# A change to a kernel

A Trainium2 kernel in raw Bass for eight cores. Each change is traced through the code before it is run; then its result is given, and at the end why.

## The inputs

From the reference program:

~~~python
kernel_name = 'mk_audio_tower_d2_tok_audfeat512_r4_4fab04'
~~~

The reference program's inputs, by name, type and shape, before any split over the cores:

~~~text
x: float32 [4, 750, 128]
L0_tok_W_z: float32 [128, 128, 2]
L0_tok_b_z: float32 [128]
L0_tok_W_f: float32 [128, 128, 2]
L0_tok_b_f: float32 [128]
L0_tok_W_o: float32 [128, 128, 2]
L0_tok_b_o: float32 [128]
L0_attn_Wqk: float32 [128, 256]
L0_attn_bqk: float32 [256]
L0_attn_Wv: float32 [128, 128]
L0_attn_bv: float32 [128]
L0_attn_Wo: float32 [128, 128]
L0_attn_bo: float32 [128]
L0_attn_rotations: float32 [8, 4, 16]
L0_ffn_router_w: float32 [128, 4]
L0_ffn_router_b: float32 [4]
L0_ffn_enc_w1: float32 [4, 128, 256]
L0_ffn_enc_b1: float32 [4, 256]
L0_ffn_enc_w2: float32 [4, 256, 256]
L0_ffn_enc_b2: float32 [4, 256]
L0_ffn_enc_g: float32 [4, 256]
L0_ffn_enc_beta: float32 [4, 256]
L0_ffn_attn_in_w: float32 [4, 256, 768]
L0_ffn_attn_in_b: float32 [4, 768]
L0_ffn_attn_out_w: float32 [4, 256, 256]
L0_ffn_attn_out_b: float32 [4, 256]
L0_ffn_lstm_wi_f: float32 [4, 256, 1024]
L0_ffn_lstm_wh_f: float32 [4, 256, 1024]
L0_ffn_lstm_b_f: float32 [4, 1024]
L0_ffn_lstm_wi_b: float32 [4, 256, 1024]
L0_ffn_lstm_wh_b: float32 [4, 256, 1024]
L0_ffn_lstm_b_b: float32 [4, 1024]
L0_ffn_sig_w1: float32 [4, 512, 256]
L0_ffn_sig_b1: float32 [4, 256]
L0_ffn_sig_w2: float32 [4, 256, 256]
L0_ffn_sig_b2: float32 [4, 256]
L0_ffn_tan_w1: float32 [4, 512, 256]
L0_ffn_tan_b1: float32 [4, 256]
L0_ffn_tan_w2: float32 [4, 256, 256]
L0_ffn_tan_b2: float32 [4, 256]
L0_ffn_dec_w1: float32 [4, 256, 256]
L0_ffn_dec_b1: float32 [4, 256]
L0_ffn_dec_w2: float32 [4, 256, 128]
L0_ffn_dec_b2: float32 [4, 128]
L0_ffn_dec_g: float32 [4, 128]
L0_ffn_dec_beta: float32 [4, 128]
L1_attn_W_Q: float32 [128, 128]
L1_attn_W_K: float32 [128, 128]
L1_attn_W_V: float32 [128, 128]
L1_ffn_pos_w: float32 [128, 1, 3]
L1_ffn_pos_b: float32 [128]
L1_ffn_qkv_w: float32 [384, 128]
L1_ffn_qkv_b: float32 [384]
L1_ffn_wo_w: float32 [128, 128]
L1_ffn_wo_b: float32 [128]
~~~

## The kernel

This version passes the check below. Parts that the changes do not touch are left out, as marked.

~~~python
from contextlib import ExitStack
import concourse.bass as bass
from concourse import mybir
ALU = mybir.AluOpType
ACT = mybir.ActivationFunctionType
F32 = mybir.dt.float32
F16 = mybir.dt.float16
BF16 = mybir.dt.bfloat16
AX = mybir.AxisListType.X
P = 128
B, T, E = 1, 749, 4
D_EXPERT = 2 * P
BANK = 512
HD = 16
# ... lines 15 to 24 left out
QUAD = 4
TILES = -(-T // P)
Q_TILES = -(-TH // P)
Q_START = [min(P * t, TH - P) for t in range(Q_TILES)]
K_SIZE = [min(P, T - P * t) for t in range(TILES)]
HALF = 3 * P
Q_PARTS = (0, 0, 0, 1, 1, 2)
K_PARTS = (0, 1, 2, 0, 1, 0)
STACK = HD * len(Q_PARTS)
HROWS = 2 * HD
TP = TILES * P
# ... lines 36 to 38 left out
S = 107
# ... lines 40 to 55 left out
def stage_tok(nc, x, w_tok, b_tok, h_out):
    with ExitStack() as ctx:
        sems = []
        ctx.callback(end_stage, nc, sems)
        sb = lambda n, shape, dt=F32: ctx.enter_context(nc.sbuf_tensor(f"tok_{n}", shape, dt))
        def sem(n):
            sems.append(nc.alloc_semaphore(f"tok_{n}"))
            return sems[-1]
# ... lines 64 to 112 left out
        def _(dve):
            for b in range(B):
# ... lines 115 to 120 left out
                nc.vector.tensor_tensor_scan(cell[:, k], gate[:, k, 1], inp[:, k], 0.0, ALU.mult, ALU.add).then_inc(step, 1)
# ... lines 122 to 125 left out
def stage_norm(nc, name, h_in, n_out, o_in=None, sum_in=None, w_o=None, cols=None, h_out=None, conv=False, pick=None,
               n_half=None, h_half=None):
    with ExitStack() as ctx:
        sems = []
        ctx.callback(end_stage, nc, sems)
        sb = lambda n, shape, dt=F32: ctx.enter_context(nc.sbuf_tensor(f"{name}_{n}", shape, dt))
        def sem(n):
            sems.append(nc.alloc_semaphore(f"{name}_{n}"))
            return sems[-1]
        norm = n_out is not None
        whole = conv or not norm
        pieces = ((0, h_in.shape[-1]),) if whole else ((0, TH), (T - TH, T))
# ... lines 138 to 142 left out
        col_sb = sb("cols", [P, 5])
# ... lines 144 to 155 left out
        v_ps = ctx.enter_context(nc.psum_tensor(f"{name}_v_ps", [P, 2 * BANK], F32))
# ... lines 157 to 161 left out
        loaded = [sem(f"loaded{b}") for b in range(N)]
# ... lines 163 to 181 left out
        def _(sp):
            if cols is not None:
                sp.dma_start(col_sb[:], cols).then_inc(w_loaded, 16)
# ... lines 185 to 188 left out
            for b, (lo, hi) in enumerate(pieces):
                sp.dma_start(h_sb[:, b], h_in[:, 0, lo:hi]).then_inc(loaded[b], 16)
                if o_in is not None:
                    sp.dma_start(o_sb[:, b], o_in[0][:, lo:hi]).then_inc(loaded[b], 16)
                    sp.dma_start(sum_sb[:, b], sum_in[0][:, lo:hi]).then_inc(loaded[b], 16)
# ... lines 194 to 205 left out
            if pick is not None:
                for n, (dst, src) in enumerate(((n_half, own[:, 0]), (h_half, own[:, 1]))):
                    sp.wait_ge(own_done, 2 * n + 2)
                    sp.dma_start(dst, src).then_inc(own_stored, 16)
                sp.wait_ge(own_stored, 32)
        @block.tensor
        def _(pe):
# ... lines 213 to 219 left out
            def mean(b):
# ... lines 221 to 226 left out
                else:
                    pe.wait_ge(loaded[b], LOADS)
# ... lines 229 to 233 left out
            def variance(b):
# ... lines 235 to 237 left out
                for lo, hi in COLUMNS:
                    mm = nc.tensor.matmul(v_ps[:, lo:hi], avg[:], sq[:, b, lo:hi], start=True, stop=True)
# ... lines 240 to 249 left out
        def _(act):
# ... lines 251 to 257 left out
            for b in range(N if norm else 0):
# ... lines 259 to 261 left out
                nc.scalar.activation(r_sb[:, b], v_ps[:, 0:width], ACT.Sqrt, bias=eps_sb[:]).then_inc(root_done, 1)
        @block.vector
        def _(dve):
# ... lines 265 to 269 left out
            if cols is not None:
                dve.wait_ge(w_loaded, W_LOADS)
            def share(b):
                dve.wait_ge(loaded[b], LOADS)
# ... lines 274 to 276 left out
            def differ(b):
                k = b
                if o_in is not None:
                    dve.wait_ge(o_mm, b + 1)
                    dve.wait_ge(loaded[b], LOADS)
                    nc.vector.scalar_tensor_tensor(h_sb[:, b], o_ps[k][:, 0:width], col_sb[:, 0:1], h_sb[:, b],
                                                   ALU.add, ALU.add).then_inc(h_done, 1)
# ... lines 284 to 289 left out
            for b in range(N):
# ... lines 291 to 302 left out
                if conv:
                    dve.wait_ge(n_done, b + 1)
                    nc.vector.tensor_scalar(y_sb[:, k], n_sb[:, k, 0:width], col_sb[:, 2:3], col_sb[:, 1:2],
                                            ALU.mult, ALU.add).then_inc(conv_step, 1)
                    for tap in (1, 2):
                        dve.wait_ge(conv_step, 3 * b + tap)
                        nc.vector.scalar_tensor_tensor(y_sb[:, k], n_sb[:, k, tap:width + tap], col_sb[:, 2 + tap:3 + tap],
                                                       y_sb[:, k], ALU.mult, ALU.add).then_inc(conv_step, 1)
                    dve.wait_ge(conv_step, 3 * b + 3)
                    nc.vector.tensor_tensor(y_sb[:, k], n_sb[:, k, 1:width + 1], y_sb[:, k], ALU.add).then_inc(ready, 1)
            if pick is not None:
                dve.wait_ge(pick_loaded, 16)
                dve.wait_ge(ready, N)
                for n, whole in enumerate((y_sb[:, 0], h_sb[:, 0])):
                    nc.vector.tensor_scalar(own[:, n], whole[:, 0:TH], pick_sb[:, 0:1], None, ALU.mult).then_inc(own_done, 1)
# ... lines 318 to 324 stand in the diff
    G = heads // 4
    TT = [(lo, min(lo + P, T)) for lo in range(0, T, P)]
    NT = len(TT)
    QK = 2 * MC
    with ExitStack() as ctx:
        sems = []
        ctx.callback(end_stage, nc, sems)
        sb = lambda n, shape, dt=F32: ctx.enter_context(nc.sbuf_tensor(f"{name}_{n}", shape, dt))
        def sem(n):
            sems.append(nc.alloc_semaphore(f"{name}_{n}"))
            return sems[-1]
        w_sb = sb("w", [P, experts, KC, 3 * F])
        col_sb = sb("cols", [P, experts, 2 * MC])
        vb_sb = sb("vb", [P, experts, F])
        s_sb = sb("s", [P, 2, KC, T])
        q_sb = sb("q", [P, TH])
# ... lines 341 to 347 stand in the diff
        s_loaded = [sem(f"s_loaded{k}") for k in range(2)]
        qk_mm = sem("qk_mm")
        whole_done = sem("whole_done")
        part_done = [sem(f"part{p}_done") for p in range(3)]
        rest_done = sem("rest_done")
        part_stored = [sem(f"part_stored{m}") for m in range(QK)]
# ... lines 354 to 360 stand in the diff
        def width(m):
            return TH if q_src is not None and m < MC else T
        def put_source(sp, e):
            sp.dma_start(s_sb[:, e % 2], src[e].rearrange("k p b t -> p k (b t)")).then_inc(s_loaded[e % 2], 16)
        @block.sync
        def _(sp):
            put_source(sp, 0)
            if q_src is not None:
                sp.dma_start(q_sb[:], q_src).then_inc(s_loaded[0], 16)
            for e in range(experts):
                sp.dma_start(w_sb[:, e], w_qkv[e].rearrange("(k p) n -> p k n", p=P)).then_inc(w_loaded[e], 16)
                sp.dma_start(col_sb[:, e], cols[e]).then_inc(w_loaded[e], 16)
                sp.dma_start(vb_sb[:, e], v_bias[e:e + 1].partition_broadcast(P)).then_inc(w_loaded[e], 16)
                if e == 0 and experts > 1:
                    put_source(sp, 1)
            for e in range(experts):
                u = G * e
                for m in range(max(QK + 1, NT)):
                    if m < NT:
# ... lines 380 to 387 stand in the diff
                        g = 2 * (qk % MC)
                        sp.wait_ge(part_done[2], QK * e + qk + 1)
                        for half in range(2):
                            sp.dma_start(dst[u + g + half].rearrange("s r t -> r s t"),
                                         part[half * 64:half * 64 + 64, qk, :, 0:width(qk)]).then_inc(part_stored[qk], 16)
                if e + 2 < experts:
                    put_source(sp, e + 2)
                if early is not None and 1 <= e <= early.first and G * e > early.put:
                    for m in range(QK):
                        sp.wait_ge(part_stored[m], 32 * e + 1)
                    for m in range(NT):
                        sp.wait_ge(v_stored[m], 16 * len(rows_of(TT[m][1] - TT[m][0])) * e + 1)
                    early.put_unit(sp, early.put, early.put)
                    early.put += 1
            for m in range(QK):
                sp.wait_ge(part_stored[m], 32 * JOBS + 1)
            for m in range(NT):
                sp.wait_ge(v_stored[m], 16 * len(rows_of(TT[m][1] - TT[m][0])) * JOBS + 1)
        @block.tensor
        def _(pe):
            for job in range(JOBS):
                e = n = job
                pe.wait_ge(w_loaded[e], 48)
                pe.wait_ge(s_loaded[n % 2], 32 if q_src is not None else 16 * (n // 2 + 1))
                for m in range(max(QK, NT)):
# ... lines 413 to 422 left out
                    if m < NT:
# ... lines 424 to 428 left out
                        for c in range(KC):
                            mm = nc.tensor.matmul(v_ps[m % 2][0:hi - lo, 0:F], s_sb[:, n % 2, c, lo:hi],
                                                  w_sb[:, e, c, 2 * F:3 * F], start=(c == 0), stop=(c == KC - 1))
                        mm.then_inc(v_mm, 1)
        @block.scalar
        def _(act):
            for job in range(JOBS):
                for m in range(QK):
                    count = QK * job + m + 1
                    k = m % 2
                    act.wait_ge(whole_done, count + 1)
                    act.wait_ge(part_stored[m], job * 32 + 1)
                    nc.scalar.activation(part[:, m, 0, 0:width(m)], whole[:, k, 0:width(m)], ACT.Copy).then_inc(part_done[0], 1)
                    act.wait_ge(rest_done, count)
# ... lines 443 to 450 stand in the diff
                def last_part(m):
                    k = m % 2
                    dve.wait_ge(part_done[1], QK * job + m + 1)
                    nc.vector.tensor_tensor(part[:, m, 2, 0:width(m)], rest[:, k, 0:width(m)], part[:, m, 1, 0:width(m)], ALU.subtract
                                            ).then_inc(part_done[2], 1)
                for m in range(max(QK, NT)):
                    if m < QK:
                        k = m % 2
                        dve.wait_ge(qk_mm, QK * job + m + 1)
                        nc.vector.tensor_scalar(whole[:, k, 0:width(m)], qk_ps[k][:, 0:width(m)], col_sb[:, e, m:m + 1],
                                                scale if m < MC else 1.0, ALU.add, ALU.mult).then_inc(whole_done, 1)
                    if m < NT:
# ... lines 463 to 471 stand in the diff
                    if m < QK:
                        dve.wait_ge(part_done[0], QK * job + m + 1)
                        nc.vector.tensor_tensor(rest[:, k, 0:width(m)], whole[:, k, 0:width(m)], part[:, m, 0, 0:width(m)], ALU.subtract).then_inc(rest_done, 1)
def stage_encode(nc, n_in, w1, w2, cols, e_out):
    D = D_EXPERT
    with ExitStack() as ctx:
        sems = []
        ctx.callback(end_stage, nc, sems)
        sb = lambda n, shape, dt=F32: ctx.enter_context(nc.sbuf_tensor(f"enc_{n}", shape, dt))
        def sem(n):
            sems.append(nc.alloc_semaphore(f"enc_{n}"))
            return sems[-1]
        w1_sb = sb("w1", [P, E, D])
        w2_sb = sb("w2", [P, E, 2, D])
        col_sb = sb("cols", [P, E, 8])
# ... lines 487 to 507 left out
        def _(sp):
            sp.dma_start(n_sb[:, 0], n_in[:, 0]).then_inc(n_loaded[0], 16)
            for e in range(E):
                sp.dma_start(w1_sb[:, e], w1[e]).then_inc(w_loaded[e], 16)
                sp.dma_start(w2_sb[:, e], w2[e].rearrange("(k p) n -> p k n", p=P)).then_inc(w_loaded[e], 16)
                sp.dma_start(col_sb[:, e], cols[e]).then_inc(w_loaded[e], 16)
# ... lines 514 to 568 left out
        def _(act):
# ... lines 570 to 575 left out
            def scaled(e):
                for m in range(2):
                    act.wait_ge(y_done, e * 2 + m + 1)
                    act.wait_ge(stored[e % 2], 16 * (e // 2))
                    nc.scalar.activation(h_sb[:, e % 2, m], x_sb[:, e % 2, m], ACT.Identity, bias=col_sb[:, e % E, 6 + m:7 + m],
                                         scale=col_sb[:, e % E, 4 + m:5 + m]).then_inc(h_done, 1)
# ... lines 582 to 621 left out
def stage_lstm_inputs(nc, o_in, sum_in, w_o, w_i, cols, xw, wh, w_mv, half_scale, w_inv):
# ... lines 623 to 625 left out
    with ExitStack() as ctx:
        sems = []
        ctx.callback(end_stage, nc, sems)
        sb = lambda n, shape, dt=F32: ctx.enter_context(nc.sbuf_tensor(f"xw_{n}", shape, dt))
        def sem(n):
            sems.append(nc.alloc_semaphore(f"xw_{n}"))
            return sems[-1]
        wo_sb = sb("wo", [P, E, 2, D])
        wi_sb = sb("wi", [P, E, 2, 2, 4 * D])
        col_sb = sb("cols", [P, E, 18])
# ... lines 636 to 643 left out
        scale = sb("scale", [P, 2 * E])
# ... lines 645 to 662 left out
        def parts(n):
            d, e = divmod(n, E)
            pairs = w_mv[:, d, e].rearrange("p k j w x -> p (k j) w x")
            return raw[:, n % RAW].rearrange("p (y x) -> p y x", x=GATE_COLS * 32), pairs[:, :, 0], pairs[:, :, 1]
        def put_o(sp, i, e):
            for c in range(2):
                for dst, src in ((o_sb, o_in), (sum_sb, sum_in)):
                    lo, hi = XW_CHUNKS[i]
                    sp.dma_start(dst[:, e % 2, c, 0:hi - lo], src[e, 0].rearrange("(c p) t -> c p t", p=P)[c][:, lo:hi]
                                 ).then_inc(o_loaded[e % 2], 16)
        @block.sync
        def _(sp):
            for e in range(E):
                sp.dma_start(col_sb[:, e], cols[e]).then_inc(cols_loaded, 16)
# ... lines 677 to 701 left out
        def _(pe):
            for i in range(trips):
# ... lines 704 to 715 left out
                for e in range(E):
                    job = i * E + e
                    for n in range(16):
                        d, m = divmod(n, 8)
# ... lines 720 to 731 left out
        def put_x(eng, i, e, n):
            d, m = divmod(n, 8)
# ... lines 734 to 758 left out
        def _(act):
            act.wait_ge(twice_done, 1)
            for i in range(trips):
# ... lines 762 to 771 left out
                for e in range(E):
                    for n in range(16):
                        out, src, bias, scale = put_x(act, i, e, n)
                        nc.scalar.activation(out, src, ACT.Identity, bias=bias, scale=scale).then_inc(x_out, 1)
# ... lines 776 to 778 left out
                        if n == 12 and 2 <= job < N + 2:
                            act.wait_ge(scaled, 3 * (job - 1))
                            whole, high, _ = parts(job - 2)
                            nc.scalar.activation(high, whole, ACT.Copy).then_inc(hi_done, 1)
        @block.vector
        def _(dve):
# ... lines 785 to 790 left out
            def scales(n):
                d, e = divmod(n, E)
                base = SCALE_STEPS * n
                own, inv = scale[:, n:n + 1], w_inv[:, n:n + 1]
# ... lines 795 to 807 left out
            def low_parts(n):
                src, hi, lo = parts(n)
                dve.wait_ge(hi_done, n + 1)
                dve.wait_ge(scaled, 3 * n + 3)
                nc.vector.tensor_tensor(lo, src, hi, ALU.subtract).then_inc(lo_done, 1)
# ... lines 813 to 831 left out
def stage_decode(nc, hist, spare, w_inv, n_in, h_in, w_s1, w_s2, w_t1, w_t2, w_d1, w_d2, w_r, cols, h_out):
    D = D_EXPERT
    S1, S2, T1, T2, D1, D2, GG, BETA, RB = 0, 2, 4, 6, 8, 10, 11, 12, 13
    with ExitStack() as ctx:
        sems = []
        ctx.callback(end_stage, nc, sems)
        sb = lambda n, shape, dt=F32: ctx.enter_context(nc.sbuf_tensor(f"dec_{n}", shape, dt))
        def sem(n):
            sems.append(nc.alloc_semaphore(f"dec_{n}"))
            return sems[-1]
# ... lines 842 to 846 left out
        col_sb = sb("cols", [P, E, 14])
# ... lines 848 to 889 left out
        def _(sp):
            for e in range(E):
                sp.dma_start(col_sb[:, e], cols[e]).then_inc(cols_loaded, 16)
            sp.dma_start(wr_sb[:], w_r).then_inc(cols_loaded, 16)
            sp.dma_start(n_sb[:, 0:width(0)], n_in[:, 0, 0:width(0)]).then_inc(n_loaded, 16)
            for e in range(E):
                for dst, src in ((s1, w_s1), (t1, w_t1)):
                    sp.dma_start(dst[:, e], src[e].rearrange("(k p) n -> p k n", p=P)).then_inc(first_loaded[e], 16)
                for dst, src in ((s2, w_s2), (t2, w_t2), (d1, w_d1), (d2, w_d2)):
                    sp.dma_start(dst[:, e], src[e].rearrange("(k p) n -> p k n", p=P)).then_inc(w_loaded[e], 16)
# ... lines 900 to 1058 left out
        def _(dve):
# ... lines 1060 to 1074 left out
            def tail(i, e):
# ... lines 1076 to 1084 left out
                nc.vector.tensor_scalar(x, x, col_sb[:, e % E, GG:GG + 1], col_sb[:, e % E, BETA:BETA + 1], ALU.mult, ALU.add
# ... lines 1086 to 1091 left out
                if e:
                    nc.vector.tensor_tensor(acc[:, 0:wide], acc[:, 0:wide], x, ALU.add).then_inc(fin, 1)
                else:
                    nc.vector.memset(top[:, 0, 0:1], 0.0).then_inc(fin, 1)
            def finish(i):
# ... lines 1097 to 1099 left out
                nc.vector.tensor_tensor(h_sb[:, 0:wide], h_sb[:, 0:wide], acc[:, 0:wide], ALU.add).then_inc(ready, 1)
            def trip(i, first_trip):
# ... lines 1102 to 1107 left out
                for e in range(E):
                    dve.wait_ge(log_mm, i * E + e + 2)
                    nc.vector.tensor_scalar(log[:, e, 0:wide], u_ps[e][:, 0:wide], col_sb[:, e, RB:RB + 1], None, ALU.add
# ... lines 1111 to 1125 left out
                for k in range(2):
                    nc.vector.tensor_tensor(top[:, k, 0:wide], log[:, 2 * k, 0:wide], log[:, 2 * k + 1, 0:wide], ALU.add).then_inc(soft, 1)
                dve.wait_ge(soft, at + 9)
                nc.vector.tensor_tensor(top[:, 0, 0:wide], top[:, 0, 0:wide], top[:, 1, 0:wide], ALU.add).then_inc(soft, 1)
# ... lines 1130 to 1134 left out
                for e in range(E):
# ... lines 1136 to 1144 left out
                    for m in range(2):
                        dve.wait_ge(d_mm, job * 2 + m + 2)
                        dve.wait_ge(y_mm, job + 1)
                        nc.vector.tensor_scalar(dh[:, m, 0:wide], d_ps[m][:, 0:wide], col_sb[:, e, D1 + m:D1 + m + 1], 0.0, ALU.add, ALU.max
# ... lines 1149 to 1152 left out
                    nc.vector.tensor_scalar(x_sb[:, e % 2, 0:wide], y_ps[:, 0:wide], col_sb[:, e, D2:D2 + 1], None, ALU.add
# ... lines 1154 to 1159 left out
def stage_retention(nc, n_in, h_in, w_q, w_k, w_v, decay, h_out):
    TT = [(lo, min(lo + P, T)) for lo in range(0, T, P)]
    NT = len(TT)
    OFF = P * (NT - 1)
    with ExitStack() as ctx:
        sems = []
        ctx.callback(end_stage, nc, sems)
        sb = lambda n, shape, dt=F32: ctx.enter_context(nc.sbuf_tensor(f"ret_{n}", shape, dt))
        def sem(n):
            sems.append(nc.alloc_semaphore(f"ret_{n}"))
            return sems[-1]
# ... lines 1171 to 1175 left out
        v_sb = sb("v", [P, NT, P])
# ... lines 1177 to 1181 left out
        v_ps = [ctx.enter_context(nc.psum_tensor(f"ret_v_ps{k}", [P, BANK], F32)) for k in range(2)]
        w_loaded = sem("w_loaded")
        loaded = [sem(f"loaded{b}") for b in range(B)]
        qk_mm, qk_out, v_mm, v_out = sem("qk_mm"), sem("qk_out"), sem("v_mm"), sem("v_out")
# ... lines 1186 to 1189 left out
        def _(sp):
# ... lines 1191 to 1193 left out
            for b in range(B):
                sp.dma_start(n_sb[:, b], n_in[:, b]).then_inc(loaded[b], 16)
                sp.dma_start(h_sb[:, b], h_in[:, b]).then_inc(loaded[b], 16)
# ... lines 1197 to 1201 left out
        def _(pe):
            pe.wait_ge(w_loaded, 64)
            for b in range(B):
                pe.wait_ge(loaded[b], 32)
# ... lines 1206 to 1211 left out
                for c, (lo, hi) in enumerate(TT):
                    if NT * b + c >= 2:
                        pe.wait_ge(v_out, NT * b + c - 1)
                    nc.tensor.matmul(v_ps[c % 2][0:hi - lo, 0:P], n_sb[:, b, lo:hi], w_sb[:, 2], start=True, stop=True
# ... lines 1216 to 1226 left out
                pe.wait_ge(v_out, NT * b + NT)
                if b:
                    pe.wait_ge(ready, b)
                for c in range(NT):
# ... lines 1231 to 1234 left out
                    for lo, hi in COLS_OF:
                        mm = nc.tensor.matmul(o_ps[:, lo:hi], v_sb[0:k1 - k0, c], a_sb[0:k1 - k0, c % 2, lo:hi],
# ... lines 1237 to 1250 left out
        def _(dve):
            for b in range(B):
                for c, (lo, hi) in enumerate(TT):
# ... lines 1254 to 1256 left out
                    nc.vector.tensor_copy(v_sb[0:hi - lo, c], v_ps[c % 2][0:hi - lo, 0:P]).then_inc(v_out, 1)
# ... lines 1258 to 1266 left out
                for c in range(NT):
                    if c + 1 < NT:
                        weighted(c + 1)
                    k0, k1 = TT[c]
                    dve.wait_ge(sg_done, NT * b + c + 1)
                    if NT * b + c >= 2:
                        dve.wait_ge(o_mm, NT * b + c - 1)
                    nc.vector.tensor_tensor(a_sb[0:k1 - k0, c % 2], sd[0:k1 - k0, c % 2], sg[0:k1 - k0, c % 2], ALU.mult
# ... lines 1275 to 1283 stand in the diff
        sb = lambda n, shape, dt=F32: stack.enter_context(nc.sbuf_tensor(f"{name}_{n}", shape, dt))
        self.q_sb = sb("q", [self.rows, self.ahead, QUAD, TP], BF16)
        self.k_sb = sb("k", [self.rows, self.ahead, QUAD, T], BF16)
        self.v_sb = sb("v", [P, self.ahead, TILES, P])
        self.loaded = [nc.alloc_semaphore(f"{name}_loaded{k}") for k in range(self.ahead)]
    def put_unit(self, sp, k, u):
        for (parts, src), dst in zip(self.parts, (self.q_sb, self.k_sb)):
            for slot, part in enumerate(parts):
# ... lines 1292 to 1301 stand in the diff
        ctx.callback(end_stage, nc, sems)
        sb = lambda n, shape, dt=F32: ctx.enter_context(nc.sbuf_tensor(f"{name}_{n}", shape, dt))
        def sem(n):
            sems.append(nc.alloc_semaphore(f"{name}_{n}"))
            return sems[-1]
        ROWS, AHEAD = early.rows, early.ahead
        q_sb, k_sb, v_sb, loaded = early.q_sb, early.k_sb, early.v_sb, early.loaded
        sems.extend(loaded)
        probT = sb("probT", [P, 3, QUAD, T])
        negmax = sb("negmax", [P, QUAD * TILES])
# ... lines 1312 to 1316 left out
        N = QUAD * TILES
# ... lines 1318 to 1321 left out
        ones_done = sem("ones_done")
# ... lines 1323 to 1332 left out
        LOADS = 16 * (2 * len(Q_PARTS) + 2)
        def put_sums(sp, k, u):
            for h in range(QUAD):
                for row, out in ((HROWS * h, o_out), (HROWS * h + HD, sum_out)):
                    sp.dma_start(out[u:u + 1, h * HD:(h + 1) * HD].rearrange("o r t -> (o r) t"),
                                 u_sb[row:row + HD, k]).then_inc(stored[k], 16)
        STORES = 16 * 2 * QUAD
        def put_rows(sp, k):
            for block32 in range(4):
                for part in range(MAX_PARTS):
                    sp.dma_start(q_sb[STACK + part:STACK + part + 1, k].rearrange("p h (t x) -> p (h t) x", t=TILES)
# ... lines 1344 to 1347 left out
        trips = units // AHEAD
# ... lines 1349 to 1359 left out
        def _(sp):
            for k in range(early.put, early.first):
                early.put_unit(sp, k, k)
            sp.wait_ge(turned, 1)
            put_rows(sp, 0)
            def unit(i, k, first, last):
                u = AHEAD * i + k
                before = not (first and k == 0)
                if before:
                    sp.wait_ge(summed, len(PARTS) * TILES * u)
                if (not last or k == 0) and u + AHEAD - 1 >= early.first:
                    early.put_unit(sp, (k + AHEAD - 1) % AHEAD, u + AHEAD - 1)
# ... lines 1372 to 1378 left out
            sp.wait_ge(u_copied, 2 * units)
            put_sums(sp, (units - 1) % 2, units - 1)
            for k in range(2):
                sp.wait_ge(stored[k], STORES * (units // 2))
        def max_job(k, n, last):
            ahead_units, tile = divmod(n + LEAD, N)
# ... lines 1385 to 1387 left out
        def logits(pe, k, n, where):
            h, t = divmod(n, TILES)
            for lo, hi in COLS_OF:
                mm = nc.tensor.matmul(where[0:K_SIZE[t], lo:hi], q_sb[0:STACK, k, h, P * t:P * t + K_SIZE[t]],
                                      k_sb[0:STACK, k, h, lo:hi], start=True, stop=True)
            mm.then_inc(logit_ready, 1)
        @block.tensor
        def _(pe):
            for a in range(LEAD):
                if a % N == 0:
                    pe.wait_ge(loaded[a // N], LOADS)
                if a >= 3:
# ... lines 1400 to 1412 stand in the diff
            def unit(i, k, first, last):
                u = AHEAD * i + k
                g0 = N * u
                for n in range(N):
                    c, h = divmod(n, QUAD)
                    very_first = first and k == 0
                    job, before = max_job(k, n, last), max_job(k, n - 1, last)
                    if job:
                        if not (very_first and n < 2):
                            pe.wait_ge(exp_done, g0 + n - 1)
                        ahead, tile = job
                        if tile == 0:
                            pe.wait_ge(loaded[ahead % AHEAD], LOADS * (i + ahead // AHEAD + 1))
                        logits(pe, ahead % AHEAD, tile, ring[2 * n % 3])
                    key_tile, part = (n - 1) // QUAD - 1, (n - 1) % QUAD
                    if not (very_first and key_tile < 0):
                        if part == 0:
                            pe.wait_ge(exp_done, g0 + QUAD * c)
                        if key_tile == 0 and part % 2 == 0 and not very_first:
                            pe.wait_ge(u_copied, 2 * u - 1 + part // 2)
                        weigh(k if key_tile >= 0 else (k - 1) % AHEAD, key_tile % TILES, part)
# ... lines 1434 to 1438 left out
                        pe.wait_ge(exp_done, g0 + n - 2)
                    for lo, hi in COLS_OF:
                        mm = nc.tensor.matmul(ring[(2 * n + 1) % 3][0:K_SIZE[c], lo:hi], k_sb[:, k, h, P * c:P * c + K_SIZE[c]],
                                              q_sb[:, k, h, lo:hi], start=True, stop=True)
                    mm.then_inc(key_ready, 1)
            trip_kinds(pe, unit)
            weigh(AHEAD - 1, TILES - 2, len(PARTS) - 1)
            pe.wait_ge(exp_done, N * units)
            for part in range(len(PARTS)):
# ... lines 1448 to 1453 stand in the diff
            def unit(i, k, first, last):
                u = AHEAD * i + k
                for n in range(N):
                    c, h = divmod(n, QUAD)
                    act.wait_ge(key_ready, N * u + n + 1)
                    if h == 0 and not (first and k == 0 and c < 3):
                        act.wait_ge(summed, len(PARTS) * (TILES * u + c - 2))
                    nc.scalar.activation(probT[0:K_SIZE[c], c % 3, h], ring[(2 * n + 1) % 3][0:K_SIZE[c], 0:T], ACT.Exp
                                         ).then_inc(exp_done, 1)
            trip_kinds(act, unit)
        @block.vector
        def _(dve):
# ... lines 1466 to 1468 left out
            def maximum(u, n, where):
                t = n % TILES
# ... lines 1471 to 1473 left out
                nc.vector.tensor_reduce(negmax[0:K_SIZE[t], n:n + 1], where[0:K_SIZE[t], 0:T], AX, ALU.max, negate=True
# ... lines 1475 to 1485 left out
            def copy_sums(i, k, first, half):
                u = AHEAD * i + k
                lo, hi = HALVES[half]
                dve.wait_ge(summed, len(PARTS) * TILES * (u + 1) - 2 + 2 * half)
# ... lines 1490 to 1502 left out
                        maximum(AHEAD * i + ahead, tile, ring[2 * n % 3])
                        if tile == N - 1:
                            turn_maxima(AHEAD * i + ahead)
                    if n in (3, 5) and not (first and k == 0):
                        if k:
                            copy_sums(i, k - 1, first, n // 4)
                        else:
                            copy_sums(i - 1, AHEAD - 1, False, n // 4)
# ... lines 1511 to 1517 stand in the diff
        sb = lambda n, shape, dt=F32: ctx.enter_context(nc.sbuf_tensor(f"{name}_{n}", shape, dt))
        def sem(n):
            sems.append(nc.alloc_semaphore(f"{name}_{n}"))
            return sems[-1]
        q_sb = sb("q", [STACK, 2, QUAD, TH], BF16)
        k_sb = sb("k", [STACK, 2, QUAD, T], BF16)
        v_sb = sb("v", [P, 2, TILES, P])
        prob = sb("prob", [P, 2, T])
        probT = sb("probT", [P, 2, QUAD, TILES, P])
        negmax = sb("negmax", [P, 2])
        u_sb = sb("u", [P, 2, TH])
        id_sb = sb("id", [P, P])
        best = sb("best", [P, 2, 2, 8])
        left = sb("left", [P, 2, T])
        expo = sb("expo", [P, 2, T])
        expo_left = sb("expo_left", [P, 2, T])
        pause = sb("pause", [P, 2, 3])
        s_ps = [ctx.enter_context(nc.psum_tensor(f"{name}_s_ps{k}", [P, 2 * BANK], F32)) for k in range(2)]
# ... lines 1536 to 1541 stand in the diff
        exp_done = sem("exp_done")
        t_ready = [sem(f"t_ready{k}") for k in range(2)]
        t_copied = [sem(f"t_copied{k}") for k in range(2)]
        u_ready = sem("u_ready")
        u_copied = sem("u_copied")
        o_stored = [sem(f"o_stored{k}") for k in range(2)]
        first_done = sem("first_done")
        negmax_done = sem("negmax_done")
        second_done = sem("second_done")
        left_done = sem("left_done")
        exp_left_done = sem("exp_left_done")
        sel_done = sem("sel_done")
        TPU = QUAD * Q_TILES
        def put_stack(sp, k, u):
            for parts, src, dst in ((Q_PARTS, q_parts, q_sb), (K_PARTS, k_parts, k_sb)):
                for slot, part in enumerate(parts):
# ... lines 1558 to 1567 stand in the diff
                for row, out in ((2 * HD * h, o_out), (2 * HD * h + HD, sum_out)):
                    sp.dma_start(out[u:u + 1, h * HD:(h + 1) * HD].rearrange("o r t -> (o r) t"),
                                 u_sb[row:row + HD, k]).then_inc(o_stored[k], 16)
        STORES = 16 * 2 * QUAD
        start_from_one(nc, (o_stored,))
        block = ctx.enter_context(nc.Block())
        pairs = units // 2
        @block.sync
        def _(sp):
            sp.dma_start(id_sb[:], ident).then_inc(const_loaded, 16)
# ... lines 1578 to 1581 left out
                    sp.wait_ge(u_ready, Q_TILES * (2 * i + k + 1))
                    put_stack(sp, k, 2 * i + 2 + k)
                    sp.wait_ge(u_copied, Q_TILES * (2 * i + k + 1))
                    put_out(sp, k, 2 * i + k)
            for k in range(2):
                sp.wait_ge(u_copied, Q_TILES * (units - 2 + k + 1))
                put_out(sp, k, units - 2 + k)
            for k in range(2):
                sp.wait_ge(o_stored[k], STORES * pairs + 1)
# ... lines 1591 to 1596 stand in the diff
                def logits(n):
                    k, (t, h) = n // TPU, divmod(n % TPU, QUAD)
                    if n % TPU == 0:
                        pe.wait_ge(qkv_loaded[k], LOADS * i + LOADS)
                    if n >= 2:
                        pe.wait_ge(exp_done, base + n - 1)
                    for a, b in ((0, BANK), (BANK, T)):
                        mm = nc.tensor.matmul(s_ps[n % 2][:, a:b], q_sb[:, k, h, Q_START[t]:Q_START[t] + P],
                                              k_sb[:, k, h, a:b], start=True, stop=True)
                    mm.then_inc(s_ready, 1)
                def turn(n):
                    pe.wait_ge(sel_done, base + n + 1)
                    for half in range(2):
                        if n >= 1:
                            pe.wait_ge(t_copied[half], base + n)
                        for c in range(3 * half, 3 * half + 3):
                            mm = nc.tensor.transpose(t_ps[half][0:K_SIZE[c], (c - 3 * half) * P:(c - 3 * half + 1) * P],
                                                     prob[:, n % 2, c * P:c * P + K_SIZE[c]], id_sb[:])
                        mm.then_inc(t_ready[half], 1)
                def weigh(m):
                    k, t = divmod(m, Q_TILES)
                    for half in range(2):
                        pe.wait_ge(t_copied[half], base + QUAD * (m + 1))
                    if m >= 1:
                        pe.wait_ge(u_copied, ubase + m)
# ... lines 1622 to 1628 stand in the diff
                logits(1)
                logits(2)
                for n in range(N):
                    if n + 3 < N:
                        logits(n + 3)
                    turn(n)
                    if n % QUAD == 1 and n > QUAD:
                        weigh(n // QUAD - 1)
                weigh(2 * Q_TILES - 1)
                pe.wait_ge(exp_done, base + N)
                for half in range(2):
                    pe.wait_ge(t_copied[half], base + N)
# ... lines 1641 to 1646 stand in the diff
                for n in range(N):
                    pool.wait_ge(exp_left_done, base + n + 1)
                    pool.wait_ge(exp_done, base + n + 1)
                    if n >= 2:
                        for half in range(2):
                            pool.wait_ge(t_ready[half], base + n - 1)
                    nc.gpsimd.tensor_tensor(prob[:, n % 2], expo[:, n % 2], expo_left[:, n % 2], ALU.subtract).then_inc(sel_done, 1)
        @block.scalar
        def _(act):
            for i in range(pairs):
                N = 2 * TPU
                base, ubase = i * N, i * (2 * Q_TILES)
                def copy_halves(n):
                    t, h = divmod(n, QUAD)
# ... lines 1661 to 1667 left out
                    nc.scalar.activation(probT[0:K_SIZE[5], t % 2, h, 5], t_ps[1][0:K_SIZE[5], 2 * P:3 * P], ACT.Copy
# ... lines 1669 to 1688 left out
        def _(dve):
            for i in range(pairs):
                N = 2 * TPU
                base, ubase = i * N, i * (2 * Q_TILES)
                def copy_sums(m):
                    k, t = divmod(m, Q_TILES)
# ... lines 1695 to 1711 left out
                for n in range(N):
# ... lines 1713 to 1716 left out
                    if n % QUAD == 0 and n > QUAD:
                        copy_sums(n // QUAD - 2)
# ... lines 1719 to 1729 left out
def stage_lstm(nc, w_mv, half_scale, xw, hist):
# ... lines 1731 to 1740 left out
    with ExitStack() as ctx:
        sems = []
        ctx.callback(end_stage, nc, sems)
        def sem(n):
            sems.append(nc.alloc_semaphore(f"lstm_{n}"))
            return sems[-1]
        def each_group(n, shape, dt=F32):
            return [ctx.enter_context(nc.sbuf_tensor(f"lstm_{n}{g}", shape(size), dt)) for g, size in enumerate(N)]
# ... lines 1749 to 1775 left out
        def columns(g, part):
# ... lines 1777 to 1826 left out
        def _(pool):
# ... lines 1828 to 1840 left out
            def low(g, j):
# ... lines 1842 to 1844 left out
                nc.gpsimd.tensor_tensor(columns(g, 0), now(g, j), columns(g, 1), ALU.subtract).then_inc(lo_done[g], 1)
# ... lines 1846 to 1869 left out
        def _(act):
            def gate_tanh(g, j):
                act.wait_ge(z_done[g], j + 1)
                nc.scalar.activation(gates[g][:, 0:O_GATE * N[g]], z_sb[g][:, 0:O_GATE * N[g]], ACT.Tanh, scale=0.5).then_inc(tanh_done[g], 1)
# ... lines 1874 to 1876 left out
            def cell_tanh(g, j):
                act.wait_ge(c_done[g], j + 1)
                nc.scalar.activation(tc_sb[g][:], gates[g][:, O_GATE * N[g]:], ACT.Tanh, scale=0.5).then_inc(h_factors[g], 1)
# ... lines 1880 to 1890 left out
        def _(dve):
            def turn(g, j, m0, m1):
                return nc.vector.transpose(zt[g][:, j % 2, m0:m1, 0:PARTS_IN * SLOT], z_ps[g][:, m0 * 32:m1 * 32])
            def total(g, j, m0, m1):
                terms = zt[g][:, j % 2, m0:m1].rearrange("p m (x n) -> p m n x", n=SLOT)[:, :, 0:N[g]]
                return nc.vector.tensor_reduce(z_sb[g][:, m0 * N[g]:m1 * N[g]].rearrange("p (m c) -> p m c", c=N[g]), terms, AX, ALU.add)
# ... lines 1897 to 1909 left out
            def products(g, j):
                dve.wait_ge(tanh_done[g], j + 1)
                nc.vector.scalar_tensor_tensor(prod[g][:], gates[g][:, 0:4 * N[g]], 1.0, gates[g][:, 4 * N[g]:8 * N[g]], ALU.add, ALU.mult
                                               ).then_inc(prod_done[g], 1)
            def cell(g, j):
                dve.wait_ge(prod_done[g], j + 1)
                nc.vector.scalar_tensor_tensor(gates[g][:, 6 * N[g]:8 * N[g]], prod[g][:, 2 * N[g]:4 * N[g]], 0.5, prod[g][:, 0:2 * N[g]],
                                               ALU.mult, ALU.add).then_inc(c_done[g], 1)
            def high(g, j):
                o, tc = factors(g)
                dve.wait_ge(h_factors[g], 2 * j + 2)
                nc.vector.tensor_tensor(columns(g, 1), o, tc, ALU.mult).then_inc(hi_done[g], 2 if j + 1 < T else 1)
# ... lines 1922 to 1955 left out
                out_total(C, j)
                cell(C, j)
            high(C, T - 1)
def audio_tower(nc, a, out):
    def scratch(name, shape, dt=F32):
        return nc.dram_tensor(f"scratch_{name}", list(shape), dt, kind="Internal").ap()
    def attention(name, src, w, cols, v_bias, experts, heads, scale, own=None):
        units = experts * B * heads // QUAD
# ... lines 1964 to 1970 stand in the diff
            early = EarlyUnits(nc, kept, name, q, k, v, units) if own is None else None
            stage_qkv(nc, f"{name}p", src, w, cols, v_bias, q, k, v, experts, heads, scale, own, early)
            if own is not None:
                stage_topk_attention(nc, name, q, k, v, o, sums, a["ident"], units)
            else:
                stage_softmax_attention(nc, name, o, sums, units, early)
        return o, sums
    h0, h1, h2, h3 = (scratch(f"h{n}", (P, B, T)) for n in range(4))
    n0, n1, n2, n3 = (scratch(f"n{n}", (P, B, T)) for n in range(4))
    h_own, n_own = scratch("h_own", (P, TH)), scratch("n_own", (P, TH))
# ... lines 1981 to 1987 left out
    enc = scratch("enc", (E, 2, P, B, T))
    stage_encode(nc, n1, a["enc_w1"], a["enc_w2"], a["cols_enc"], enc)
    oe = attention("atte", enc, a["attn_in_w"], a["cols_qkve"], a["bve"], E, 16, 1.0 / 4.0)
    xw = scratch("xw", (2, E, P, T, GATE_COLS))
    recurrent = ExitStack()
    with recurrent:
        keep = lambda name, shape, dt=F32: recurrent.enter_context(nc.sbuf_tensor(f"lstm_{name}", shape, dt))
# ... lines 1995 to 2004 left out
    stage_norm(nc, "norm3", h3, n3, cols=a["cols_o1"], conv=True, pick=a["pick"], n_half=n_own, h_half=h_own)
    o1 = attention("att1", as_source(n3), a["w_qkv1"], a["cols_qkv1"], a["bv1"], 1, 8, float(P) ** -0.5, own=n_own)
    stage_norm(nc, "norm4", h_own.rearrange("p (b t) -> p b t", b=B), None, *by_batch(o1), a["wo1"], a["cols_o1"], out)
def kernel(**inputs):
# ... lines 2009 to 2013 left out
    columns = lambda v: v.reshape(-1, P).T
# ... lines 2015 to 2017 left out
    off = P * (TILES - 1)
# ... lines 2019 to 2021 left out
    arrays = {
        "w_tok": np.stack([g[n].transpose(1, 2, 0) for n in taps], axis=1),
        "b_tok": np.stack([g["L0_tok_b_z"], g["L0_tok_b_f"], g["L0_tok_b_o"]], axis=1),
        "w_qkv0": np.concatenate([g["L0_attn_Wqk"], g["L0_attn_Wv"]], axis=1)[None],
        "cols_qkv0": columns(g["L0_attn_bqk"])[None],
        "bv0": g["L0_attn_bv"][None],
        "wo0": g["L0_attn_Wo"],
        "cols_o0": np.concatenate([columns(g["L0_attn_bo"])] + [zero] * 4, axis=1),
# ... lines 2030 to 2035 left out
        "wi_f": ffn("lstm_wi_f"), "wi_b": ffn("lstm_wi_b"), "wh": np.stack([tiles(ffn("lstm_wh_f")), tiles(ffn("lstm_wh_b"))]),
# ... lines 2037 to 2045 left out
        "cols_o1": np.concatenate([columns(g["L1_ffn_wo_b"]), columns(g["L1_ffn_pos_b"]), g["L1_ffn_pos_w"][:, 0]], axis=1),
        "w_qkv1": g["L1_ffn_qkv_w"].T[None],
        "cols_qkv1": columns(g["L1_ffn_qkv_b"][:2 * P])[None],
        "bv1": g["L1_ffn_qkv_b"][None, 2 * P:],
        "wo1": g["L1_ffn_wo_w"].T,
        "ident": np.eye(P, dtype=np.float32),
# ... lines 2052 to 2054 left out
    for name, array in arrays.items():
        feed[f"in_{name}"] = np.ascontiguousarray(array)
        a[name] = nc.dram_tensor(f"in_{name}", list(array.shape), mybir.dt.from_np(array.dtype), kind="ExternalInput").ap()
# ... lines 2058 to 2066 left out
    return np.stack([np.concatenate([own[2 * b], own[2 * b + 1][2 * TH - T:]]) for b in range(BATCHES)])
~~~

## The check

Each version is built for the chip and then run in the instruction-level simulator with its race detector on. The run must end, and the outputs must be finite and agree with the reference within bounds. A version can fail by a data race, a semaphore race, a deadlock, NaN or inf, wrong values, a read of memory that it has not written, or a refusal by the build. The simulator fills memory that was never written with NaN and refuses most reads of bytes that still belong to an earlier tile.

## Change 1, to the kernel above

~~~diff
--- before.py
+++ after.py
@@ -318,7 +318,7 @@
                     dve.wait_ge(own_done, 2 * n + 1)
                     nc.vector.scalar_tensor_tensor(own[:, n], whole[:, T - TH:T], pick_sb[:, 1:2], own[:, n], ALU.mult, ALU.add
                                                    ).then_inc(own_done, 1)
-def stage_qkv(nc, name, src, w_qkv, cols, v_bias, q_parts, k_parts, v_aug, experts, heads, scale, q_src=None, early=None):
+def stage_qkv(nc, name, src, w_qkv, cols, v_bias, q_parts, k_parts, v_out, experts, heads, scale, q_src=None, early=None):
     KC = src.shape[1]
     F = heads * HD
     MC = F // P
@@ -341,7 +341,7 @@
         whole = sb("whole", [P, 2, T])
         rest = sb("rest", [P, 2, T])
         part = sb("part", [P, QK, 3, T], BF16)
-        v_sb = sb("v", [P, NT, G, 4, 2 * HD])
+        v_sb = sb("v", [P, NT, F])
         qk_ps = [ctx.enter_context(nc.psum_tensor(f"{name}_qk_ps{k}", [P, 2 * BANK], F32)) for k in range(2)]
         v_ps = [ctx.enter_context(nc.psum_tensor(f"{name}_v_ps{k}", [P, BANK], F32)) for k in range(2)]
         w_loaded = [sem(f"w_loaded{e}") for e in range(experts)]
@@ -354,7 +354,6 @@
         v_mm = sem("v_mm")
         v_done = sem("v_done")
         v_stored = [sem(f"v_stored{m}") for m in range(NT)]
-        ones_done = sem("ones_done")
         start_from_one(nc, (part_stored, v_done, v_stored, whole_done,))
         block = ctx.enter_context(nc.Block())
         JOBS = experts
@@ -380,8 +379,7 @@
                         lo, hi = TT[m]
                         sp.wait_ge(v_done, NT * e + m + 2)
                         for a, b in rows_of(hi - lo):
-                            sp.dma_start(v_aug[u:u + G, lo + a:lo + b].rearrange("g t n -> t g n"),
-                                         v_sb[a:b, m].rearrange("p g h d -> p g (h d)")).then_inc(v_stored[m], 16)
+                            sp.dma_start(v_out[e, lo + a:lo + b], v_sb[a:b, m]).then_inc(v_stored[m], 16)
                     if 1 <= m <= QK:
                         qk = m - 1
                         dst = q_parts if qk < MC else k_parts
@@ -443,8 +441,6 @@
                     nc.scalar.activation(part[:, m, 1, 0:width(m)], rest[:, k, 0:width(m)], ACT.Copy).then_inc(part_done[1], 1)
         @block.vector
         def _(dve):
-            nc.vector.memset(v_sb[:], 1.0).then_inc(ones_done, 1)
-            dve.wait_ge(ones_done, 1)
             for job in range(JOBS):
                 e = job
                 dve.wait_ge(w_loaded[e], 48)
@@ -463,9 +459,9 @@
                         lo, hi = TT[m]
                         dve.wait_ge(v_mm, NT * job + m + 1)
                         dve.wait_ge(v_stored[m], job * 16 * len(rows_of(hi - lo)) + 1)
-                        nc.vector.tensor_tensor(v_sb[0:hi - lo, m, :, :, 0:HD],
-                                                v_ps[m % 2][0:hi - lo, 0:F].rearrange("p (g h d) -> p g h d", g=G, h=4),
-                                                vb_sb[0:hi - lo, e].rearrange("p (g h d) -> p g h d", g=G, h=4), ALU.add
+                        by_head = lambda x: x.rearrange("p (g h d) -> p g h d", g=G, h=QUAD)
+                        nc.vector.tensor_tensor(v_sb[0:hi - lo, m].rearrange("p (g d h) -> p g h d", g=G, h=QUAD),
+                                                by_head(v_ps[m % 2][0:hi - lo, 0:F]), by_head(vb_sb[0:hi - lo, e]), ALU.add
                                                 ).then_inc(v_done, 1)
                     if 1 <= m <= QK:
                         last_part(m - 1)
@@ -1275,9 +1271,14 @@
                                             ).then_inc(a_done, 1)
                 dve.wait_ge(o_mm, NT * b + NT)
                 nc.vector.tensor_tensor(h_sb[:, b], h_sb[:, b], o_ps[:, 0:T], ALU.add).then_inc(ready, 1)
+def values_of_unit(v, u):
+    e, g = divmod(u, v.shape[-1] // (QUAD * HD))
+    return v[e, :, QUAD * HD * g:QUAD * HD * (g + 1)]
+def values_and_ones(columns, h):
+    return columns.rearrange("p (x h) -> p x h", h=QUAD)[:, :, h]
 class EarlyUnits:
-    def __init__(self, nc, stack, name, q_parts, k_parts, v_aug, units):
-        self.parts, self.v_aug = ((Q_PARTS, q_parts), (K_PARTS, k_parts)), v_aug
+    def __init__(self, nc, stack, name, q_parts, k_parts, v, units):
+        self.parts, self.v = ((Q_PARTS, q_parts), (K_PARTS, k_parts)), v
         self.rows, self.ahead = STACK + MAX_PARTS, min(UNITS_AHEAD, units)
         self.first = max(self.ahead - 1, min(2, units))
         self.put = 0
@@ -1292,10 +1293,10 @@
                 sp.dma_start(dst[slot * HD:(slot + 1) * HD, k, :, 0:T],
                              src[u:u + 1, part].rearrange("o (h r) t -> r (o h) t", r=HD)
                              ).then_inc(self.loaded[k], 16)
-        sp.dma_start(self.v_sb[:, k, 0:TILES - 1], self.v_aug[u:u + 1, 0:(TILES - 1) * P].rearrange("o (c p) n -> p (o c) n", p=P)
+        v = values_of_unit(self.v, u)
+        sp.dma_start(self.v_sb[:, k, 0:TILES - 1, 0:QUAD * HD], v[0:(TILES - 1) * P].rearrange("(c p) n -> p c n", p=P)
                      ).then_inc(self.loaded[k], 16)
-        sp.dma_start(self.v_sb[0:K_SIZE[-1], k, TILES - 1], self.v_aug[u:u + 1, (TILES - 1) * P:T].rearrange("o p n -> (o p) n")
-                     ).then_inc(self.loaded[k], 16)
+        sp.dma_start(self.v_sb[0:K_SIZE[-1], k, TILES - 1, 0:QUAD * HD], v[(TILES - 1) * P:T]).then_inc(self.loaded[k], 16)
 def stage_softmax_attention(nc, name, o_out, sum_out, units, early):
     with ExitStack() as ctx:
         sems = []
@@ -1400,13 +1401,13 @@
                     pe.wait_ge(max_ready, a - 2)
                 logits(pe, a // N, a % N, ring[a % 3])
             pe.wait_ge(max_ready, LEAD)
-            pe.wait_ge(ones_done, 1)
+            pe.wait_ge(ones_done, 2)
             def weigh(k, c, part):
                 lo, hi = PARTS[part]
                 at = lo + (BANK - HALVES[1][0]) * (part // 2)
                 for h in range(QUAD):
                     mm = nc.tensor.matmul(u_ps[HROWS * h:HROWS * (h + 1), at:at + hi - lo],
-                                          v_sb[0:K_SIZE[c], k, c, HROWS * h:HROWS * (h + 1)],
+                                          values_and_ones(v_sb[0:K_SIZE[c], k, c], h),
                                           probT[0:K_SIZE[c], c % 3, h, lo:hi], start=(c == 0 and part % 2 == 0),
                                           stop=(c == TILES - 1 and part % 2 == 1))
                 mm.then_inc(summed, 1)
@@ -1448,6 +1449,8 @@
                 weigh(AHEAD - 1, TILES - 1, part)
         @block.gpsimd
         def _(pool):
+            nc.gpsimd.memset(v_sb[:, :, :, QUAD * HD:], 1.0).then_inc(ones_done, 1)
+            pool.wait_ge(ones_done, 1)
             nc.gpsimd.memset(k_sb[STACK:ROWS], 1.0).then_inc(ones_done, 1)
         @block.scalar
         def _(act):
@@ -1511,7 +1514,7 @@
             trip_kinds(dve, unit)
             for half in range(2):
                 copy_sums(trips - 1, AHEAD - 1, False, half)
-def stage_topk_attention(nc, name, q_parts, k_parts, v_aug, o_out, sum_out, ident, units):
+def stage_topk_attention(nc, name, q_parts, k_parts, v, o_out, sum_out, ident, units):
     with ExitStack() as ctx:
         sems = []
         ctx.callback(end_stage, nc, sems)
@@ -1536,6 +1539,7 @@
         t_ps = [ctx.enter_context(nc.psum_tensor(f"{name}_t_ps{k}", [P, BANK], F32)) for k in range(2)]
         u_ps = ctx.enter_context(nc.psum_tensor(f"{name}_u_ps", [P, BANK], F32))
         const_loaded = sem("const_loaded")
+        ones_done = sem("ones_done")
         qkv_loaded = [sem(f"qkv_loaded{k}") for k in range(2)]
         s_ready = sem("s_ready")
         max_ready = sem("max_ready")
@@ -1558,10 +1562,10 @@
                     sp.dma_start(dst[slot * HD:(slot + 1) * HD, k],
                                  src[u:u + 1, part].rearrange("o (h r) t -> r (o h) t", r=HD)
                                  ).then_inc(qkv_loaded[k], 16)
-            sp.dma_start(v_sb[:, k, 0:TILES - 1], v_aug[u:u + 1, 0:(TILES - 1) * P].rearrange("o (c p) n -> p (o c) n", p=P)
+            of_unit = values_of_unit(v, u)
+            sp.dma_start(v_sb[:, k, 0:TILES - 1, 0:QUAD * HD], of_unit[0:(TILES - 1) * P].rearrange("(c p) n -> p c n", p=P)
                          ).then_inc(qkv_loaded[k], 16)
-            sp.dma_start(v_sb[0:K_SIZE[-1], k, TILES - 1], v_aug[u:u + 1, (TILES - 1) * P:T].rearrange("o p n -> (o p) n")
-                         ).then_inc(qkv_loaded[k], 16)
+            sp.dma_start(v_sb[0:K_SIZE[-1], k, TILES - 1, 0:QUAD * HD], of_unit[(TILES - 1) * P:T]).then_inc(qkv_loaded[k], 16)
         LOADS = 16 * (2 * len(Q_PARTS) + 2)
         def put_out(sp, k, u):
             for h in range(QUAD):
@@ -1591,6 +1595,7 @@
         @block.tensor
         def _(pe):
             pe.wait_ge(const_loaded, 16)
+            pe.wait_ge(ones_done, 1)
             for i in range(pairs):
                 N = 2 * TPU
                 base, ubase = i * N, i * (2 * Q_TILES)
@@ -1622,7 +1627,7 @@
                     for c in range(TILES):
                         for h in range(QUAD):
                             mm = nc.tensor.matmul(u_ps[32 * h:32 * h + 32, (m % 4) * P:(m % 4 + 1) * P],
-                                                  v_sb[0:K_SIZE[c], k, c, 32 * h:32 * h + 32],
+                                                  values_and_ones(v_sb[0:K_SIZE[c], k, c], h),
                                                   probT[0:K_SIZE[c], m % 2, h, c], start=(c == 0), stop=(c == TILES - 1))
                     mm.then_inc(u_ready, 1)
                 logits(0)
@@ -1641,6 +1646,7 @@
                 pe.wait_ge(u_copied, ubase + 2 * Q_TILES)
         @block.gpsimd
         def _(pool):
+            nc.gpsimd.memset(v_sb[:, :, :, QUAD * HD:], 1.0).then_inc(ones_done, 1)
             for i in range(pairs):
                 N = 2 * TPU
                 base = i * N
@@ -1964,7 +1970,7 @@
         queries = T if own is None else TH
         q = scratch(f"{name}_q", (units, 3, QUAD * HD, queries), BF16)
         k = scratch(f"{name}_k", (units, 3, QUAD * HD, T), BF16)
-        v = scratch(f"{name}_v", (units, T, P))
+        v = scratch(f"{name}_v", (experts, T, heads * HD))
         o = scratch(f"{name}_o", (units, QUAD * HD, queries))
         sums = scratch(f"{name}_sums", (units, QUAD * HD, queries))
         with ExitStack() as kept:
~~~

### Trace

1. The hunks in order.
 - `stage_qkv` signature: `v_aug` becomes `v_out`.
 - `v_sb` goes from `[P, NT, G, 4, 32]` to `[P, NT, F]`, which is half the bytes.
 - `ones_done` leaves `stage_qkv`.
 - The V store becomes `v_out[e, lo + a:lo + b]` from `v_sb[a:b, m]`, still counted on `v_stored[m]`.
 - DVE loses its memset and the wait on it.
 - The V bias add writes through `"p (g d h) -> p g h d"`.
 - `values_of_unit` and `values_and_ones` are new, and `EarlyUnits` keeps `v`.
 - `put_unit` loads only columns 0:64 of `v_sb`.
 - Softmax: PE waits `ones_done` for 2, the stationary operand is strided, and Pool gains a memset.
 - Top-k: the same loads and operand, a new `ones_done`, a PE wait and a Pool memset.
 - The DRAM scratch `v` becomes `(experts, T, heads * HD)`.

2. Column order. The bias add puts unit g, head h, component d at column 64g + 4d + h. For F = 256 (16 heads, G = 4), g=0, h=0, d=0 goes to column 0; g=1, h=2, d=7 to 64+28+2 = 94; g=3, h=3, d=15 to 192+60+3 = 255. For F = 128, G is 2 and the last column is 127. Every column is written once. The inputs run in (g h d) order, and the output view has the same logical shape [rows, G, 4, 16], so values pair correctly.

3. Is that output legal on VectorE? Its free dims are (64, G), (1, 4), (4, 16): three. The Trainium skill's page on VectorE scalar operands describes the tensor_tensor layout as three 3-D patterns, and three free dims fit. Only one input, `v_ps`, is in PSUM; `vb_sb` and the output are in SBUF and all start at partition 0. The output is fp32 with element steps, so alignment holds.

4. Reading back. `values_and_ones` views 128 columns as x*4 + h. For h=0: 0, 4, ..., 60, then 64, 68, ..., 124. For h=3: 3, 7, ..., 63, then 67, ..., 127. That is 16 values in d order followed by 16 columns of the ones half. The output rows `HROWS*h` up to 32h+31 therefore keep values first and sums after, which is what `put_sums` and `put_out` take at `HROWS * h` and `HROWS * h + HD`. The stationary operand is [K, 32] with step 4 along the partition; dim 0 still steps one row.

5. Unit numbering. `units = experts * B * heads // QUAD` with B = 1 gives experts*G. `v.shape[-1] // 64` is G: 4 for atte, 2 for att1. For atte, u=0 gives (0, 0), u=5 gives (1, 1), u=15 gives (3, 3). The slice `v[e, :, 64g:64g+64]` is [749, 64]. Rows 0:640 rearrange to [128, 5, 64], matching `v_sb[:, k, 0:5, 0:64]`; rows 640:749 are 109 by 64, matching `K_SIZE[-1]` = 749-640 = 109. Both shapes agree. Q and K still address `src[u:u + 1, part]`, with an unchanged number.

6. Stores and their counts. For each tile m, `rows_of` pieces each issue one DMA and add 16, as before, so the DVE wait `job * 16 * len(rows_of(hi - lo)) + 1` and the final waits keep their sums. `v_done` still gets one increment per tile, with SP waiting `NT * e + m + 2` from a start of one. Tile e=0, m=0 waits for 2; e=1, m=5 waits for 6+5+2 = 13, reached by start 1 plus 12 adds. The tail tile stores 109 rows from written rows only.

7. Can an early load read V in DRAM before it is stored? `early.put_unit` runs when `G * e > early.put`, so unit u belongs to an expert below e. SP first waits `v_stored[m]` at 16*pieces*e + 1. Could job e's own stores fill that count while job e-1's are in flight? DVE holds job e's write of tile m until `v_stored[m]` shows job e-1's stores complete, and the store waits on that write. So the count cannot be borrowed. In-flight stores of job e touch `v[e]`, while the load touches `v[e-1]` or lower: disjoint rows of the scratch. The final waits cover loads in the attention stage.

8. Who writes the ones in softmax? The loads never touch columns 64:128 in any slot, and Pool fills all `AHEAD` slots and all tiles once. An early load may be in flight while Pool writes, but its bytes are columns 0:64 of each tile and the memset's are 64:128. No later load overwrites the ones, so one fill serves every unit. Rows 109 and up of the last tile are never read past, because the operand takes `0:K_SIZE[c]`.

9. Order of that fill. Pool does the V memset with an increment to 1, waits for 1, then the K memset to 2. PE waits for 2 before `weigh` is even defined, so both are complete. The Trainium skill warns that consecutive Pool instructions are no barrier between Q7 cores; here the completion wait stands between them and they share no bytes anyway. The earlier wait of 1 matched a single increment, so the semaphore starts at zero and 2 is reachable. The LEAD logits before this wait read only rows `0:STACK`, not the ones rows. Other waits on `ones_done`, if any, would lie in omitted lines.

10. Top-k. `ones_done` is made through `sem`, hence joins `sems` for `end_stage`, and it is not in `start_from_one`, which lists only `o_stored`. Pool's memset precedes the loop and depends on nothing, so PE's wait of 1 is met. Pool then waits `exp_left_done` as before; no cycle arises, since the memset comes first. Columns 64: are untouched by `put_stack`, so reloading slot k later keeps the ones. `LOADS` is 16*(12+2), and two V DMAs remain. The memset covers [P, 2, 6, 64] in SBUF, legal for GpSimd.

11. DVE after the removed memset. The removed wait covered only the ones; the bias add still waits `w_loaded`, `v_mm` and `v_stored`. All F columns of a stored row are now written by the bias add itself, so no store reads unwritten bytes. PSUM use, the `v_ps` banks and the `start` flags are unchanged, and SBUF shrinks in `stage_qkv` without growing elsewhere.

12. Weighing. Layout, unit map, counts and ordering all close. The riskiest new access is the strided stationary read of the ones half in softmax, written by Pool beside in-flight loads; `pe.wait_ge(ones_done, 2)` and the disjoint column ranges close it. What remains is the unseen lines and builder limits on the strided operands. The forecast is a pass.

Verdict before the run: it passes the check (chance of passing: 90 in 100).

### Result

The version passed the check. It also gave the right result on a Trainium2 chip.

## Why change 1 passed

A near version failed with a data race:

~~~text
RaceCondition: Serialization hazard (Pool instruction with Q7 core 6 writing SBUF partitions 96-111 then Pool instruction with Q7 core 0 writing SBUF partitions 96-111): the earlier instruction is Pool instruction #5 and engine Pool is only synchronized with Pool instructions through #4 when the current instruction issues; two Q7 cores both reading, or both writing, the same 16 SBUF partitions at the same time can corrupt data and hang the Pool engine (seen on trn2 hardware). Make the Pool engine wait for the earlier instruction's completion before it issues the current one.
Earlier instruction:
[cut]
~~~

From that version to this one:

~~~diff
--- before.py
+++ after.py
@@ -1451,4 +1451,5 @@
         def _(pool):
             nc.gpsimd.memset(v_sb[:, :, :, QUAD * HD:], 1.0).then_inc(ones_done, 1)
+            pool.wait_ge(ones_done, 1)
             nc.gpsimd.memset(k_sb[STACK:ROWS], 1.0).then_inc(ones_done, 1)
         @block.scalar
~~~

The most fragile place is Pool's pair of memsets in `stage_softmax_attention`. `v_sb[:, :, :, QUAD * HD:]` starts at partition 0 and spans all 128, so Q7 core 6 writes partitions 96-111. `k_sb[STACK:ROWS]` starts at `STACK`, which is 16 * 6 = 96. Cores are counted from the operand's start partition, so core 0 serves 96-111 there. Two cores would write into the same 16 partitions, although the tensors are different.

The near version lacks only `pool.wait_ge(ones_done, 1)` between the two, and its message names exactly core 6, core 0 and partitions 96-111. Pool instruction #5 is likely the `v_sb` memset, since the message as printed gives no source line. The deciding rule comes from the message: two Q7 cores both writing the same 16 partitions need Pool to wait for the first instruction's completion. The skill page supplies the ground, that consecutive Pool instructions are no barrier between cores. The first memset's increment brings `ones_done` to 1, so the wait is met only on its completion. In the passing kernel before this change, the `k_sb` memset was the block's only Pool instruction.

PE's `pe.wait_ge(ones_done, 2)` then orders both fills before `weigh`. Simulator and chip runs passed; no chip run of the near version is shown.

The trace in hindsight. The forecast was right. Step 9 decided it: it saw that "the completion wait stands between them" and cited the Pool warning. No step is stated falsely.

Its added remark "they share no bytes anyway" is true of the tensors but gives no protection: the hazard goes by partitions, and both memsets touch 96-111 with different cores. Step 9 never worked out that core overlap, and step 12 ranked the strided stationary read above the memset pair, so the real risk was closed without being fully identified.

The result settles step 12's doubt about the build accepting the strided operands. Step 9's proviso about other `ones_done` waits in omitted lines remains unread; the run found no fault there.

To carry over. When a change puts a second Pool compute instruction beside one whose operand starts at another partition, count the Q7 cores from each start; if different cores meet on the same 16 partitions, look for a completion wait between the two, even when the tensors are different.
